# A change to a kernel

A Trainium2 kernel in Tile for eight cores. Each change is traced through the code before it is run; then its result is given, and at the end why.

## The inputs

From the reference program:

~~~python
kernel_name = 'mk_seq_preln_d2_jaxref_r4_d866c9'
~~~

The reference program's inputs, by name, type and shape, before any split over the cores:

~~~text
L0_attn_x: bfloat16 [16, 512, 256]
L0_attn_w_qkv: bfloat16 [256, 768]
L0_attn_b_qkv: bfloat16 [768]
L0_attn_w_out: bfloat16 [256, 256]
L0_attn_b_out: bfloat16 [256]
L0_ffn_U1: bfloat16 [256, 64]
L0_ffn_V1: bfloat16 [64, 1024]
L0_ffn_b1: bfloat16 [1024]
L0_ffn_U2: bfloat16 [1024, 64]
L0_ffn_V2: bfloat16 [64, 256]
L0_ffn_b2: bfloat16 [256]
L1_attn_Wqkv: bfloat16 [16, 48]
L1_attn_bqkv: bfloat16 [48]
L1_attn_Wr: bfloat16 [256, 256]
L1_attn_br: bfloat16 [256]
L1_ffn_w_up: bfloat16 [1024, 256]
L1_ffn_w_down: bfloat16 [256, 1024]
~~~

## The kernel

This version passes the check below. Parts that the changes do not touch are left out, as marked.

~~~python
import numpy as np
from concourse import mybir
from concourse.kernels.custom_comms.operand import get_peer_info
from concourse.libnrt import ArmIdentity
F32 = mybir.dt.float32
BF = mybir.dt.bfloat16
ACT = mybir.ActivationFunctionType
ALU = mybir.AluOpType
AX = mybir.AxisListType
SEQ = ("core_a", "core_b", "hbm")
def input_shard_spec():
    return {"L0_attn_x": (SEQ, None, None)}
SWITCH = 0.5
WINDOW = 0.4
# ... lines 15 to 30 stand in the diff
    def run(self, *streams):
        live = []
        def start(gen, serial, t, prio):
            st = [gen, serial, t, None, t, False, prio]
            if advance(st):
                live.append(st)
        def advance(st):
            while True:
                try:
                    r = next(st[0])
                except StopIteration:
                    return False
# ... lines 43 to 49 stand in the diff
                    grant(st, r)
                elif r[0] == "pipe":
                    st[5] = r[1]
                    if not r[1]:
                        st[2] = max(st[2], st[4])
                elif r[0] == "unlock":
                    self.held[r[1]] -= 1
                    self.done["free", r[1]] = st[2]
                elif r[0] == "done":
                    self.done[r[1]] = self.last if not st[1] else st[4]
                else:
                    start(r[1], r[2], self.last if not st[1] else st[4], st[6] + 0.1)
        def grant(st, r):
            if r[0] == "lock":
# ... lines 64 to 70 stand in the diff
            clk = {}
            pen = 0
            for e, c in st[3]:
                eng = e[0]
                if eng == "A" and len(e) > 1 and self.table not in (None, e):
                    c += 1.28
                    pen = SWITCH
# ... lines 78 to 83 left out
        while live:
            moved = False
            cand = []
            for st in live:
# ... lines 88 to 96 left out
                cand.append((*plan(st), st))
# ... lines 98 to 100 left out
            first = min(c[0] for c in cand) + WINDOW
            b, t, clk, st = max((c for c in cand if c[0] <= first), key=lambda c: (c[3][6], -c[0]))
            self.clk.update(clk)
            for e, c in st[3]:
                if e[0] == "A" and len(e) > 1:
# ... lines 106 to 116 left out
def ac(n, k=1, psum=True):
    return k * (0.055 if psum else 0.095) + n * 0.000833
def dv(n, k=1, rate=1):
    return k * 0.067 + n / 960 / rate
class K:
    def __init__(self, tc, ins, outs):
        self.tc, self.nc, self.ins, self.out = tc, tc.nc, ins, outs[0]
    def load(self):
        nc, ins, cp = self.nc, self.ins, self.cp
        sp, ac = nc.sync, nc.scalar
# ... lines 127 to 141 left out
        ident = nc.inline_tensor(np.eye(128, dtype=np.float32), name="ident_c")
        self.idf = cp.tile([128, 128], F32, name="idf")
        self.ident = cp.tile([128, 128], BF, name="ident")
        ldx(0, 0, sp)
        ac.dma_start(out=self.idf[:], in_=ident[:, :])
# ... lines 147 to 150 left out
        ac.dma_start(out=self.bq0[:], in_=ins["L0_attn_b_qkv"][:].partition_broadcast(128))
# ... lines 152 to 154 left out
        self.wdT = cp.tile([128, 8, 256], BF, name="wdT")
        sp.dma_start_transpose(out=self.wuT[:], in_=ins["L1_ffn_w_up"][:, :])
        sp.dma_start_transpose(out=self.wdT[:], in_=ins["L1_ffn_w_down"][:, :])
        self.mhalf = cp.tile([128, 4], F32, name="mhalf")
        nc.gpsimd.memset(self.mhalf[:], -0.5)
        self.phalf = cp.tile([128, 4], F32, name="phalf")
        nc.gpsimd.memset(self.phalf[:], 0.5)
        self.ones1 = cp.tile([1, 512], BF, name="ones1")
        nc.gpsimd.memset(self.ones1[:], 1.0)
        self.QK = {s: cp.tile([128, 4, 2, 16, 32], BF, name=f"QK{s}") for s in range(2)}
# ... lines 165 to 176 left out
        self.V = {}
# ... lines 178 to 180 left out
        self.QT = {s: cp.tile([128, 4, 2, 512], BF, name=f"QT{s}") for s in range(2)}
        self.AT = {s: cp.tile([128, 4, 256], BF, name=f"AT{s}") for s in range(2)}
        xt = {s: cp.tile([128, 4, 256], F32, name=f"X{s}") for s in range(2)}
        self.X = {(k, s): xt[s] for k in range(3) for s in range(2)}
        self.xnT = {s: cp.tile([128, 2, 512], BF, name=f"xnT{s}") for s in range(2)}
        self.atT = {s: cp.tile([128, 2, 512], BF, name=f"atT{s}") for s in range(2)}
        self.PT = {s: cp.tile([65, 512], BF, name=f"PT{s}") for s in range(2)}
        self.QTT = {s: cp.tile([65, 512], BF, name=f"QTT{s}") for s in range(2)}
        self.H = {s: self.QK[s][:].rearrange("p a b c d -> p (a b c d)").rearrange("p (f n) -> p f n", f=8) for s in range(2)}
# ... lines 190 to 196 left out
    def load2(self):
        nc, ins, cp = self.nc, self.ins, self.cp
        sp = nc.sync
# ... lines 200 to 215 left out
        self.U1 = mat("L0_ffn_U1", 256, 64)
        self.V1 = cp.tile([65, 1024], BF, name="V1")
        sp.dma_start(out=self.V1[0:64, :], in_=ins["L0_ffn_V1"][:, :])
        sp.dma_start(out=self.V1[64:65, :], in_=ins["L0_ffn_b1"][:].rearrange("(o n) -> o n", o=1))
        self.U2 = mat("L0_ffn_U2", 1024, 64)
        self.V2 = cp.tile([65, 256], BF, name="V2")
        sp.dma_start(out=self.V2[0:64, :], in_=ins["L0_ffn_V2"][:, :])
        sp.dma_start(out=self.V2[64:65, :], in_=ins["L0_ffn_b2"][:].rearrange("(o n) -> o n", o=1))
# ... lines 224 to 227 left out
        for qk in range(2):
# ... lines 229 to 238 left out
            for r2 in range(2):
                t = cp.tile([128, 128], BF, name=f"bd{qk}{r2}")
                nc.gpsimd.memset(t[:], 0.0)
                for hh in range(4):
                    sp.dma_start(
                        out=t[64 * r2 + 16 * hh:64 * r2 + 16 * hh + 16, 32 * hh:32 * hh + 16],
                        in_=W[:, 16 * qk:16 * qk + 16],
                    )
                self.bd[qk, r2] = t
        self.bdv = cp.tile([128, 128], BF, name="bdv")
        nc.gpsimd.memset(self.bdv[:], 0.0)
        for h in range(8):
            sp.dma_start(out=self.bdv[16 * h:16 * h + 16, 16 * h:16 * h + 16], in_=W[:, 32:48])
        self.bv = cp.tile([128, 16], BF, name="bv")
        sp.dma_start(out=self.bv[:], in_=bq[32:48].partition_broadcast(128))
        self.Wr = mat("L1_attn_Wr", 256, 256)
        self.br = row("L1_attn_br", 256)
    def qk_ones(self, s):
        self.nc.gpsimd.memset(self.QK[s][:, :, 0, :, 16:32], 0.25)
        self.nc.gpsimd.memset(self.QK[s][:, :, 1, :, 16:32], 1.0)
    def tern_sum(self):
        nc = self.nc
        self.tsum = self.cp.tile([128, 2], F32, name="tsum")
        for i, w in enumerate((self.wuT, self.wdT)):
# ... lines 263 to 266 left out
    def tern(self):
        nc, cp = self.nc, self.cp
        ps = self.ps.tile([128, 512], F32, name="mm", tag="mm")
        nc.tensor.matmul(ps[:, 0:2], lhsT=self.onesf[:], rhs=self.tsum[:], start=True, stop=True)
        thr = cp.tile([128, 2], F32, name="thr")
        nthr = cp.tile([128, 2], F32, name="nthr")
        nc.vector.tensor_scalar(thr[:], ps[:, 0:2], 0.5 / (1024 * 256), None, op0=ALU.mult)
        nc.vector.tensor_scalar(nthr[:], ps[:, 0:2], -0.5 / (1024 * 256), None, op0=ALU.mult)
        neg = self.y[:].rearrange("p a b -> p (a b)")
        for i, w in enumerate((self.wuT, self.wdT)):
            wf = w[:].rearrange("p a b -> p (a b)")
            nc.vector.tensor_scalar(neg, wf, nthr[:, i:i + 1], None, op0=ALU.is_lt)
# ... lines 279 to 284 stand in the diff
        n = b - a
        mv = wk.tile([128, 4, 2], F32, name="mv", tag="mv", bufs=4)
        st = wk.tile([128, 4, 6], F32, name="st", tag="st", bufs=4)
        yield ("pipe", True)
        for it in range(a, b):
            yield [("V", 0.34)]
            nc.vector.bn_stats(st[:, it - a, :], src(it))
        yield ("pipe", False)
        yield [("V", 0.08 * n)]
        for it in range(a, b):
            nc.vector.bn_aggr(mv[:, it - a, :], st[:, it - a, :])
        rs = wk.tile([128, 4], F32, name="rs", tag="rs", bufs=4)
        if act:
            yield [("Ars", 0.1)]
            nc.scalar.activation(rs[:, 0:n], mv[:, 0:n, 1], ACT.Abs_reciprocal_sqrt, bias=self.eps[:, 0:1])
        else:
            yield [("P", 0.4 + n * 0.24 * (1 if extra is None else 2))]
            nc.gpsimd.tensor_scalar(rs[:, 0:n], mv[:, 0:n, 1], 1e-5, None, op0=ALU.add)
            nc.gpsimd.tensor_tensor(rs[:, 0:n], rs[:, 0:n], self.mhalf[:, 0:n], op=ALU.pow)
            if extra is not None:
                a_ = self.rms(mv, rs, n)
                yield [("V", 0.6)]
                rs = extra(a_, rs, n)
        nb = wk.tile([128, 4], F32, name="nb", tag="nb", bufs=4)
        yield [("V", 0.08)]
        nc.vector.scalar_tensor_tensor(
# ... lines 311 to 339 stand in the diff
        nc.gpsimd.tensor_tensor(a[:, 0:n], mv[:, 0:n, 1], self.phalf[:, 0:n], op=ALU.pow)
        nc.gpsimd.tensor_tensor(a[:, 0:n], a[:, 0:n], rs[:, 0:n], op=ALU.mult)
        return a
    def qkv0(self, s, fast=False):
        nc, wk = self.nc, self.wk
        if fast:
            nc.gpsimd.tensor_scalar(
                self.bq0[:, 256:512], self.bq0[:, 256:512], -2.0, 0.0, op0=ALU.mult, op1=ALU.add
            )
# ... lines 349 to 365 stand in the diff
                        start=kt == 0, stop=fast and kt == 1,
                    )
                if not fast:
# ... lines 369 to 390 stand in the diff
                if fast and qk == 0:
# ... lines 392 to 403 stand in the diff
            for qk, o in ((0, 16), (1, 19)):
                n_, l_ = nrm[:, :, 16 * qk:16 * qk + 16], lo[:, :, 16 * qk:16 * qk + 16]
                sl = [QK[:, :, qk, :, o + j] for j in range(3)]
                if step == 0:
                    nc.vector.tensor_copy(sl[0], n_)
                elif step == 1:
                    nc.vector.tensor_tensor(l_, n_, sl[0], op=ALU.subtract)
                elif step == 2:
# ... lines 412 to 434 stand in the diff
        (384, ((3, 3, 1), (2, 2, 2))),
    )
    BASE = (0, 384, 896, 1280)
    OFF = {
        (1, 1): 0, (0, 0): 128, (0, 1): 256, (0, 2): 384, (0, 3): 512, (1, 2): 640, (1, 3): 768,
        (3, 3): 896, (2, 2): 1024, (2, 3): 1152,
    }
    CS = ((0,), (1, 2))
    def sc_mm(self, t, s, g, hh, c, rows):
        QT, r0 = self.QT[s], 32 * hh
        off = 0
        for jb, q0, nq in self.CH[c][1]:
            w = 128 * nq
            self.nc.tensor.matmul(
                t[:, off:off + w],
                lhsT=QT[r0:r0 + rows, g, 1, 128 * jb:128 * jb + 128],
                rhs=QT[r0:r0 + rows, g, 0, 128 * q0:128 * q0 + w],
                start=off == 0, stop=True, skip_group_check=True,
            )
            off += w
    def newP(self, l, s, g):
        self.P[l, s, g] = self.pp.tile([128, 4, 1280], BF, name="P", tag="P")
    def dens(self):
        nc = self.nc
        todo = [(s, g, c, hh) for s in range(2) for g in range(4) for c in range(3) for hh in range(4)]
        ahead = []
        def issue():
            s, g, c, hh = todo[len(ahead)]
            t = self.sp.tile([128, 512], F32, name="sc", tag="den", bufs=2)
            self.sc_mm(t, s, g, hh, c, 22)
            ahead.append(t)
        for i, (s, g, c, hh) in enumerate(todo):
            while len(ahead) < min(i + 2, len(todo)):
                s2, g2 = todo[len(ahead)][0:2]
                if len(ahead) > i and ("QT", s2, g2) not in self.w.done:
                    break
                yield ("need", ("QT", s2, g2), 0.2)
                issue()
            n = self.CH[c][0]
            yield [("Ars", ac(n))]
            if (0, s, g) not in self.P:
                self.newP(0, s, g)
            nc.scalar.activation(
                self.P[0, s, g][:, hh, self.BASE[c]:self.BASE[c + 1]], ahead[i][:, 0:n], ACT.Abs_reciprocal_sqrt,
                bias=self.eps[:, 1:2],
# ... lines 480 to 491 stand in the diff
            self.sc_mm(t, s, g, hh, c, 16)
            ahead.append(t)
        for i, (s, g, half, c, hh) in enumerate(todo):
            yield ("need", ("D", s, g, c), 0.2)
            while len(ahead) < min(i + 3, len(todo)) and ("QT", todo[len(ahead)][0], todo[len(ahead)][1]) in self.w.done:
                issue()
            n = self.CH[c][0]
            P = self.P[0, s, g]
            yield [("V", dv(n))]
            v = P[:, hh, self.BASE[c]:self.BASE[c + 1]]
            nc.vector.tensor_tensor(v, ahead[i][:, 0:n], v, op=ALU.mult)
            if (c, hh) not in ((0, 2), (2, 2)):
                continue
            a, b = (0, 384) if half == 0 else (384, 1280)
            yield [("V", dv(1536, 1, 2) if half == 0 else dv(2688, 1, 2))]
            if half:
                v = P[:, 3, a:b]
                nc.gpsimd.tensor_tensor(v, v, v, op=ALU.mult)
                v = P[:, 0:3, a:b]
            else:
                v = P[:, :, a:b]
            nc.vector.tensor_tensor(v, v, v, op=ALU.mult)
            yield [("V", dv(1536 if half == 0 else 2688, 1, 4))]
            nc.vector.tensor_scalar(v, v, SMAX * 4, None, op0=ALU.min)
            yield ("done", ("T", s, g, half, 0))
            if half:
                v = P[:, 3, a:b]
# ... lines 519 to 526 stand in the diff
        v = P[:, :, o:o + 256]
        nc.gpsimd.affine_select(
            out=v, in_=v, pattern=[[0, 8], [1, 128]], compare_op=ALU.is_gt if strict else ALU.is_ge,
            fill=1.0 if strict else 0.0, base=0, channel_multiplier=-1,
        )
    def pv(self, l, s, g, half):
        nc, wk = self.nc, self.wk
        yield [("P", 1.25)]
        self.diag(self.P[l, s, g], half, l == 1)
        if l == 1:
            for e in (2, 4)[1 - s:]:
                yield ("need", ("V1", s, e), 0.2)
        yield ("lock", "O")
        yield [("T", 0.4 + 0.6 * half)]
        V = self.V[l, s]
        O = self.op.tile([128, 2, 4, 17], F32, name="O", tag="O")
        first = True
        if l == 1:
            for i in range(2):
                it = 2 * half + i
                for jb in range(it + 1, 4):
                    nc.tensor.matmul(
                        O[:, i, :, :].rearrange("p h d -> p (h d)"), lhsT=self.onesP[:],
                        rhs=V[:, jb, 4 * g:4 * g + 4, :].rearrange("p h d -> p (h d)"),
                        start=first, stop=True, skip_group_check=True,
                    )
                    first = False
        for hh in range(4):
            h = 4 * g + hh
            P = self.P[l, s, g][:, hh, :]
            for i in range(2):
                it = 2 * half + i
                for jb in range(it + 1):
                    o = self.OFF[jb, it]
                    nc.tensor.matmul(
                        O[:, i, hh, :], lhsT=P[:, o:o + 128], rhs=V[:, jb, h, :],
                        start=first, stop=True, skip_group_check=True,
# ... lines 564 to 566 left out
        rl = self.norm(O, s, g, 2 * half, 2)
        nc.gpsimd.tensor_scalar(
            self.ok[:, 8 * l + 4 * s + g, 8 * half:8 * half + 8], rl[:, 0:2, :].rearrange("p a b -> p (a b)"),
            1.0 / LIMIT, None, op0=ALU.is_ge,
        )
        yield ("unlock", "O")
        yield ("done", ("pv", l, s, g, half))
    def norm(self, O, s, g, a, n):
        nc, wk = self.nc, self.wk
        rl = wk.tile([128, 4, 4], F32, name="rl", tag="rl", bufs=3)
        nc.vector.reciprocal(rl[:, 0:n, :], O[:, :, :, 16])
        nc.vector.tensor_tensor(
            self.AT[s][:, a:a + n, 64 * g:64 * g + 64].rearrange("p t (h d) -> p t h d", d=16), O[:, :, :, 0:16],
            rl[:, 0:n, :].unsqueeze(3).to_broadcast([128, n, 4, 16]), op=ALU.mult,
        )
        return rl
    def ex(self, s, g, half):
        nc = self.nc
        for k in range(1 + half):
            yield ("need", ("T", s, g, half, k if half else 1), 0.15)
            P = self.P[0, s, g]
            v = P[:, 2 * k:2 * k + 2, 384:1280] if half else P[:, :, 0:384]
            yield [("Aexp", ac(1536 if half == 0 else 1792, 1, False))]
            nc.scalar.activation(v, v, ACT.Exp, scale=0.25, bias=self.shift[:])
# ... lines 591 to 622 stand in the diff
        return self.oproj(s, self.Wr, self.br, self.X[1, s], self.X[2, s], halves)
    def up(self, s, its, mm, act, tab):
        nc = self.nc
        H = self.H[s]
# ... lines 627 to 719 stand in the diff
        def extra(a, rs, n):
            nc.vector.tensor_scalar(a[:, 0:n], a[:, 0:n], 1e-8, None, op0=ALU.add)
            nc.vector.reciprocal(a[:, 0:n], a[:, 0:n])
            nc.vector.tensor_tensor(a[:, 0:n], a[:, 0:n], rs[:, 0:n], op=ALU.mult)
            return a
        yield from self.ln(lambda it: X[:, it, :], s, extra, its=its)
        H = self.H[s]
        def mm(dst, f, c, n, st):
            for kt in range(2):
                nc.tensor.matmul(
                    dst, lhsT=self.wuT[:, kt, 128 * f:128 * f + 128], rhs=self.xnT[s][:, kt, c:c + n],
                    start=st and kt == 0, stop=kt == 1, skip_group_check=True,
                )
        yield from self.up(s, its, mm, ACT.Gelu, "Ag1")
        for it in range(*its):
            yield ("spawn", self.down(s, it), True)
# ... lines 736 to 765 stand in the diff
        QT, V = self.QT[s], self.V[l, s]
        for g in range(4):
            O = self.op.tile([128, 4, 4, 17], F32, name="O", tag="O")
            first = True
            for it in range(4):
                w = 128 * (it + 1)
                nk = w if l == 0 else 512
                for hh in range(4):
                    r0 = 32 * hh
                    t = self.sp.tile([128, 512], F32, name="sc", tag="dd", bufs=3)
                    nc.tensor.matmul(
                        t[:, 0:w], lhsT=QT[r0:r0 + 16, g, 0, 128 * it:w], rhs=QT[r0:r0 + 16, g, 1, 0:w],
# ... lines 778 to 780 left out
                    if l == 0:
                        t2 = self.sp.tile([128, 512], F32, name="sc", tag="den", bufs=2)
                        nc.tensor.matmul(
                            t2[:, 0:w], lhsT=QT[r0:r0 + 22, g, 0, 128 * it:w], rhs=QT[r0:r0 + 22, g, 1, 0:w],
# ... lines 785 to 787 left out
                        nc.scalar.activation(R[:, 0:w], t2[:, 0:w], ACT.Abs_reciprocal_sqrt, bias=self.eps[:, 1:2])
                        nc.vector.tensor_tensor(S[:, 0:w], t[:, 0:w], R[:, 0:w], op=ALU.mult)
                        nc.vector.tensor_tensor(S[:, 0:w], S[:, 0:w], S[:, 0:w], op=ALU.mult)
# ... lines 791 to 800 left out
                    nc.vector.tensor_reduce(out=m[:], in_=S[:, 0:nk], axis=AX.X, op=ALU.max)
                    nm = sl.tile([128, 1], F32, name="nm", tag="nm")
                    nc.vector.tensor_scalar(nm[:], m[:], -0.25, None, op0=ALU.mult)
                    P = sl.tile([128, 512], BF, name="Pb", tag="Pb")
                    nc.scalar.activation(P[:, 0:nk], S[:, 0:nk], ACT.Exp, scale=0.25, bias=nm[:])
                    pt = self.ps.tile([128, 4, 128], BF, name="tp", tag="mm")
                    for jb in range(nk // 128):
                        nc.tensor.transpose(pt[:, jb, :], P[:, 128 * jb:128 * jb + 128], self.ident[:])
                    PT = sl.tile([128, 4, 128], BF, name="PTs", tag="PTs")
# ... lines 810 to 829 left out
    def flag(self):
        nc, wk = self.nc, self.wk
        okm = wk.tile([128, 1], F32, name="okm", bufs=1)
        nc.vector.tensor_reduce(out=okm[:], in_=self.ok[:].rearrange("p a b -> p (a b)"), axis=AX.X, op=ALU.min)
        ps = self.ps.tile([128, 512], F32, name="mm", tag="mm")
# ... lines 835 to 843 left out
    def send(self, cc, sem, s, its):
# ... lines 845 to 874 left out
    def flags(self, cc, sem):
        nc, wk = self.nc, self.wk
# ... lines 877 to 879 left out
        fm = wk.tile([1, 1], F32, name="fm", bufs=1)
        nc.vector.tensor_reduce(out=fm[:], in_=self.fls[:].rearrange("p a b -> p (a b)"), axis=AX.X, op=ALU.min)
        self.fi = self.cp.tile([1, 1], mybir.dt.int32, name="fi")
        nc.vector.tensor_copy(self.fi[:], fm[:])
    def again(self, rv):
        nc, tc = self.nc, self.tc
        with tc.If(rv < TRIG), tc.sbuf_pool(name="ev", bufs=1) as ev:
            with tc.sbuf_pool(name="sl", bufs=2) as self.sl:
                self.redo()
            every = ev.tile([128, 8, 2048], BF, name="every")
            mine = self.y[:].rearrange("p t d -> p (t d)")
            with tc.collective(replica_groups=[list(range(8))], shared_outs=[every[:]], sems=1) as cc:
# ... lines 892 to 895 left out
    def exps(self, order):
        for s, g, half in order:
            yield from self.ex(s, g, half)
    def att1(self, s, its, cs):
        half = its[0] // 2
        for g in range(4):
            for e in (2, 4)[1 - s:its[1] // 2]:
# ... lines 903 to 910 stand in the diff
        halves = range(its[0] // 2, its[1] // 2)
        for h in halves:
            for g in range(4):
                yield ("need", ("pv", 0, s, g, h), 0.2)
        yield from self.oproj0(s, halves)
        yield from self.ffn0(s, its)
        cs = [c for h in halves for c in self.CS[h]]
        yield ("spawn", self.att1(s, its, cs), False)
        yield from self.qkv1(s, its)
    def chain1(self, s, its):
        halves = range(its[0] // 2, its[1] // 2)
        for h in halves:
            for g in range(4):
                yield ("need", ("pv", 1, s, g, h), 0.2)
        yield from self.oproj1(s, halves)
        yield ("need", "tern", 0)
        yield from self.ffn1(s, its)
        for it in range(*its):
            yield ("need", ("y", s, it), 0.1)
        yield [("P", 0.1)]
        self.send(self.cc, self.cc.sems[s + its[0] // 2], s, its)
    def terns(self):
        yield ("need", ("D", 1, 3, 2), 0.0)
        yield [("A", 3.6)]
        self.tern_sum()
        yield ("need", ("pv", 1, 0, 0, 0), 0.0)
        yield [("V", 3.0)]
        self.tern()
        yield ("done", "tern")
    def flagss(self):
        for s in range(2):
            for g in range(4):
                for h in range(2):
                    yield ("need", ("pv", 1, s, g, h), 3.0)
        yield [("V", 0.4)]
        self.flags(self.cc, self.cc.sems[3])
# ... lines 947 to 957 stand in the diff
            w.run(
                (self.qkv0(0, True), True, 3.2, 9),
                (self.qkv0(1), True, 5.2, 8),
                (self.chain0(0, W), True, 0, 7.8),
                (self.chain0(1, A), True, 0, 7.7),
# ... lines 963 to 967 left out
                (self.chain1(1, A), True, 0, 6),
                (self.chain1(1, B), True, 0, 8.6),
                (self.terns(), True, 0, 1),
                (self.flagss(), True, 0, 2),
            )
# ... lines 973 to 978 stand in the diff
            tc.psum_pool(name="ps", bufs=2) as self.ps,
            tc.psum_pool(name="sp", bufs=2) as self.sp,
            tc.psum_pool(name="op", bufs=1) as self.op,
        ):
          with tc.sbuf_pool(name="pp", bufs=9) as self.pp:
# ... lines 984 to 989 left out
~~~

## The check

Each version is built for the chip and then run in the instruction-level simulator with its race detector on. The run must end, and the outputs must be finite and agree with the reference within bounds. A version can fail by a data race, a semaphore race, a deadlock, NaN or inf, wrong values, a read of memory that it has not written, or a refusal by the build. The simulator fills memory that was never written with NaN and refuses most reads of bytes that still belong to an earlier tile. Tile gives a tile its slot at its first write; tiles of one tag take their slots in the order in which the code first writes them, while other ready work may be reordered; a deadlock over slots is found when the kernel is built. The race detector takes semaphore waits and drains, with what follows from them, as order. Queue order serves between TensorE's matmuls and transposes, except in the row-tile case below; on another engine it does not order a compute instruction's write after an earlier compute instruction's read, whatever the distance. It also counts as data races, when nothing orders them, two engines on one PSUM bank and 32-partition quadrant, reads included; two matmuls from different row tiles of one tiling mode into one bank and quadrant; and two Pool instructions in which different Q7 cores both read or both write the same 16 partitions, the cores being counted from each operand's start partition. A wait on an engine's compute instruction covers its earlier compute instructions. Most reads of SBUF or PSUM bytes last written under another tensor's name are refused, padding included.

## Change 1, to the kernel above

~~~diff
--- before.py
+++ after.py
@@ -15,16 +15,20 @@
 SHIFT = 87.0
 SMAX = 174.0
 TRIG = 128
+BUFS = {"mm": 2, "den": 2, "dd": 3}
 MANUAL = {mybir.EngineType.Activation, mybir.EngineType.PE, mybir.EngineType.DVE}
 LIMIT = float(np.exp(SMAX - SHIFT - 0.5))
 class Weave:
-    def __init__(self):
+    def __init__(self, banks):
         self.clk = {}
         self.done = {}
         self.table = None
         self.held = {}
-        self.cap = {"O": 1, "mm": 1, "dd": 2}
+        self.cap = {"O": 1}
+        self.banks = banks
     def blocked(self, r):
+        if r[0] == "bank":
+            return not self.banks
         if r[0] == "lock":
             return self.held.get(r[1], 0) >= self.cap[r[1]]
         return r[1] not in self.done
@@ -43,7 +47,7 @@
                 if isinstance(r, list):
                     st[3] = r
                     return True
-                if r[0] in ("need", "lock"):
+                if r[0] in ("need", "lock", "bank"):
                     if self.blocked(r):
                         st[3] = r
                         return True
@@ -64,7 +68,7 @@
                 self.held[r[1]] = self.held.get(r[1], 0) + 1
                 if self.cap[r[1]] == 1:
                     st[2] = max(st[2], self.done.get(("free", r[1]), 0.0))
-            else:
+            elif r[0] == "need":
                 st[2] = max(st[2], self.done[r[1]] + r[2])
         def plan(st):
             t = st[2]
@@ -279,6 +283,22 @@
             nc.vector.scalar_tensor_tensor(
                 out=wf, in0=wf, scalar=thr[:, i:i + 1], in1=neg, op0=ALU.is_gt, op1=ALU.subtract
             )
+    def pieces(self, jobs):
+        held = []
+        n = 0
+        jobs = list(jobs)
+        while n < len(jobs) or held:
+            while n < len(jobs) and (not held or (len(held) < 2 and self.banks)):
+                yield ("bank",)
+                shape, dtype, pre, post = jobs[n]
+                tag = self.banks.pop()
+                p = (self.ps if tag == "mm" else self.sp).tile(shape, dtype, name="bk", tag=tag, bufs=BUFS[tag])
+                yield from pre(p)
+                held.append((p, tag, post))
+                n += 1
+            p, tag, post = held.pop(0)
+            yield from post(p)
+            self.banks.insert(0, tag)
     def ln(self, src, s, extra=None, act=False, its=(0, 4)):
         nc, wk = self.nc, self.wk
         a, b = its
@@ -311,29 +331,31 @@
             out=nb[:, 0:n], in0=mv[:, 0:n, 0], scalar=-1.0, in1=rs[:, 0:n], op0=ALU.mult, op1=ALU.mult
         )
         xn = wk.tile([128, 4, 256], BF, name="xn", tag="xn", bufs=2)
-        for half in range(n // 2):
-            yield ("lock", "mm")
-            yield ("pipe", True)
-            pt = self.ps.tile([128, 2, 2, 128], BF, name="tp", tag="mm")
-            for i2 in (1, 0):
-                k = 2 * half + i2
-                it = a + k
-                yield [("A", 0.3) if i2 and act else ("P", 0.55) if i2 else ("V", 0.3), ("T", 0.25)]
-                if i2 and act:
-                    nc.scalar.activation(
-                        xn[:, it, :], src(it), ACT.Identity, scale=rs[:, k:k + 1], bias=nb[:, k:k + 1]
-                    )
-                else:
-                    (nc.gpsimd if i2 else nc.vector).tensor_scalar(
-                        xn[:, it, :], src(it), rs[:, k:k + 1], nb[:, k:k + 1], op0=ALU.mult, op1=ALU.add
-                    )
-                for kt in range(2):
-                    nc.tensor.transpose(pt[:, kt, i2, :], xn[:, it, 128 * kt:128 * kt + 128], self.ident[:])
-            c = 128 * a + 256 * half
-            yield ("pipe", False)
-            yield [("V", 0.4)]
-            nc.vector.tensor_copy(self.xnT[s][:, :, c:c + 256], pt[:].rearrange("p k i c -> p k (i c)"))
-            yield ("unlock", "mm")
+        yield ("pipe", True)
+        for k in (1, 0, 3, 2)[:n]:
+            it = a + k
+            yield [("A", 0.3) if k % 2 and act else ("P", 0.55) if k % 2 else ("V", 0.3)]
+            if k % 2 and act:
+                nc.scalar.activation(xn[:, it, :], src(it), ACT.Identity, scale=rs[:, k:k + 1], bias=nb[:, k:k + 1])
+            else:
+                (nc.gpsimd if k % 2 else nc.vector).tensor_scalar(
+                    xn[:, it, :], src(it), rs[:, k:k + 1], nb[:, k:k + 1], op0=ALU.mult, op1=ALU.add
+                )
+        yield ("pipe", False)
+        def job(half):
+            def pre(pt):
+                yield [("T", 0.5)]
+                for i2 in range(2):
+                    for kt in range(2):
+                        nc.tensor.transpose(
+                            pt[:, kt, i2, :], xn[:, a + 2 * half + i2, 128 * kt:128 * kt + 128], self.ident[:]
+                        )
+            def post(pt):
+                c = 128 * a + 256 * half
+                yield [("V", 0.36)]
+                nc.vector.tensor_copy(self.xnT[s][:, :, c:c + 256], pt[:].rearrange("p k i c -> p k (i c)"))
+            return [128, 2, 2, 128], BF, pre, post
+        yield from self.pieces(job(h) for h in range(n // 2))
     def rms(self, mv, rs, n):
         nc = self.nc
         a = self.wk.tile([128, 4], F32, name="ra", tag="ra", bufs=2)
@@ -349,17 +371,9 @@
         yield from self.ln(lambda it: self.x[:, 4 * s + it, :], s, act=fast)
         nrm = wk.tile([128, 4, 32], F32, name="nrm", tag="nrm", bufs=2)
         QK, V = self.QK[s], self.V[0, s]
-        sqs = {}
-        def reduce(it):
-            nc.vector.tensor_reduce(
-                out=nrm[:, it, :], in_=sqs[it][:].rearrange("p q h d -> p (q h) d"), axis=AX.X, op=ALU.add
-            )
-        yield ("pipe", True)
-        for it in range(4):
-            for c, (o, n) in enumerate(((0, 512), (512, 256))):
-                yield [("T", n * 0.0018), ("V", 0.35 * (2 - c))] if fast else [
-                    ("T", n * 0.003), *([] if c else [("V", 0.35)]), ("A", 0.27)]
-                p = self.ps.tile([128, 512], F32, name="mm", tag="mm")
+        def job(it, c, o, n):
+            def pre(p):
+                yield [("T", n * (0.0018 if fast else 0.003))]
                 for kt in range(2):
                     nc.tensor.matmul(
                         p[:, 0:n], lhsT=self.xnT[s][:, kt, 128 * it:128 * it + 128], rhs=self.wqkv[:, kt, o:o + n],
@@ -369,22 +383,32 @@
                     nc.tensor.matmul(
                         p[:, 0:n], lhsT=self.ones1[:, 0:128], rhs=self.bqkv[:, o:o + n], start=False, stop=True
                     )
+            def post(p):
                 pv = p[:, 0:n].rearrange("p (h d) -> p h d", d=16)
                 bv = self.bq0[:, o:o + n].rearrange("p (h d) -> p h d", d=16)
                 if c == 0 and fast:
+                    yield [("V", 0.7)]
                     nc.vector.tensor_tensor(QK[:, it, 0, :, 0:16], pv[:, 0:16, :], bv[:, 0:16, :], op=ALU.add)
                     nc.vector.scalar_tensor_tensor(
                         out=QK[:, it, 1, :, 0:16], in0=pv[:, 16:32, :], scalar=-2.0, in1=bv[:, 16:32, :],
                         op0=ALU.mult, op1=ALU.add,
                     )
                 elif c == 0:
+                    yield [("V", 0.35)]
                     nc.vector.tensor_copy(QK[:, it, 0, :, 0:16], pv[:, 0:16, :])
+                    yield [("A", 0.27)]
                     nc.scalar.mul(QK[:, it, 1, :, 0:16], pv[:, 16:32, :], -2.0)
                 elif fast:
+                    yield [("V", 0.35)]
                     nc.vector.tensor_tensor(V[:, it, :, 0:16], pv[:, 0:16, :], bv[:, 0:16, :], op=ALU.add)
                 else:
+                    yield [("A", 0.27)]
                     nc.scalar.copy(V[:, it, :, 0:16], pv[:, 0:16, :])
-            sq = sqs[it] = wk.tile([128, 2, 16, 16], F32, name="sq", tag="sq", bufs=2)
+                if c == 0:
+                    yield ("spawn", norms(it), True)
+            return [128, 512], F32, pre, post
+        def norms(it):
+            sq = wk.tile([128, 2, 16, 16], F32, name="sq", tag="sq", bufs=2)
             yield [("P", 0.65)] if fast else [("P", 1.3)]
             for qk in range(2):
                 v = QK[:, it, qk, :, 0:16]
@@ -392,12 +416,14 @@
                     nc.scalar.activation(sq[:, qk, :, :], v, ACT.Square)
                 else:
                     nc.gpsimd.tensor_tensor(sq[:, qk, :, :], v, v, op=ALU.mult)
-            if it:
-                yield [("V", 0.6)]
-                reduce(it - 1)
-        yield ("pipe", False)
-        yield [("V", 0.6)]
-        reduce(3)
+            yield [("V", 0.6)]
+            nc.vector.tensor_reduce(
+                out=nrm[:, it, :], in_=sq[:].rearrange("p q h d -> p (q h) d"), axis=AX.X, op=ALU.add
+            )
+            yield ("done", ("nrm", s, it))
+        yield from self.pieces(job(it, c, o, n) for it in range(4) for c, (o, n) in enumerate(((0, 512), (512, 256))))
+        for it in range(4):
+            yield ("need", ("nrm", s, it), 0.1)
         lo = wk.tile([128, 4, 32], F32, name="lo", tag="lo", bufs=2)
         yield [("V", 1.2)]
         for step in range(4):
@@ -412,23 +438,25 @@
                     nc.vector.tensor_copy(sl[1], l_)
                 else:
                     nc.vector.tensor_tensor(sl[2], l_, sl[1], op=ALU.subtract)
-        yield ("pipe", True)
-        for g in range(4):
-            alt = not fast or g % 2
-            yield [("T", 0.9), ("A", 0.9) if alt else ("V", 0.6)]
-            pt = self.ps.tile([128, 2, 512], BF, name="tp", tag="mm")
-            for qk in range(2):
-                for it in range(4):
-                    nc.tensor.transpose(
-                        pt[:, qk, 128 * it:128 * it + 128],
-                        QK[:, it, qk, 4 * g:4 * g + 4, :].rearrange("p h d -> p (h d)"), self.ident[:],
-                    )
-            if alt:
-                nc.scalar.copy(self.QT[s][:, g, :, :], pt[:])
-            else:
-                nc.vector.tensor_copy(self.QT[s][:, g, :, :], pt[:])
-            yield ("done", ("QT", s, g))
-        yield ("pipe", False)
+        def tjob(g):
+            def pre(pt):
+                yield [("T", 0.9)]
+                for qk in range(2):
+                    for it in range(4):
+                        nc.tensor.transpose(
+                            pt[:, qk, 128 * it:128 * it + 128],
+                            QK[:, it, qk, 4 * g:4 * g + 4, :].rearrange("p h d -> p (h d)"), self.ident[:],
+                        )
+            def post(pt):
+                alt = not fast or g % 2
+                yield [("A", 0.9) if alt else ("V", 0.6)]
+                if alt:
+                    nc.scalar.copy(self.QT[s][:, g, :, :], pt[:])
+                else:
+                    nc.vector.tensor_copy(self.QT[s][:, g, :, :], pt[:])
+                yield ("done", ("QT", s, g))
+            return [128, 2, 512], BF, pre, post
+        yield from self.pieces(tjob(g) for g in range(4))
     CH = (
         (384, ((1, 1, 1), (0, 0, 2))),
         (512, ((0, 2, 2), (1, 2, 2))),
@@ -480,12 +508,11 @@
             )
             if hh == 3:
                 yield ("done", ("D", s, g, c))
+        self.banks += ["den"] * 2
     def dotss(self, order):
         nc = self.nc
         todo = [(s, g, half, c, hh) for s, g, half in order for c in self.CS[half] for hh in (3, 0, 1, 2)]
         ahead = []
-        yield ("lock", "dd")
-        yield ("lock", "dd")
         def issue():
             s, g, half, c, hh = todo[len(ahead)]
             t = self.sp.tile([128, 512], F32, name="sc", tag="dd", bufs=3)
@@ -519,8 +546,7 @@
                 yield [("V", dv(896, 1, 4))]
                 nc.vector.tensor_scalar(v, v, SMAX * 4, None, op0=ALU.min)
             yield ("done", ("T", s, g, half, 1))
-        yield ("unlock", "dd")
-        yield ("unlock", "dd")
+        self.banks += ["dd"] * 3
     def diag(self, P, half, strict):
         nc = self.nc
         o = 896 * half
@@ -591,32 +617,40 @@
         yield ("spawn", self.pv(0, s, g, half), True)
     def oproj(self, s, w, b, src, dst, halves=(0, 1)):
         nc = self.nc
-        for half in halves:
-            yield [("T", 0.45), ("V", 0.4)]
-            pt = self.ps.tile([128, 2, 2, 128], BF, name="tp", tag="mm")
-            for i2 in range(2):
-                for kt in range(2):
-                    nc.tensor.transpose(
-                        pt[:, kt, i2, :], self.AT[s][:, 2 * half + i2, 128 * kt:128 * kt + 128], self.ident[:]
-                    )
-            nc.vector.tensor_copy(
-                self.atT[s][:, :, 256 * half:256 * half + 256], pt[:].rearrange("p k i c -> p k (i c)")
-            )
-            yield [("T", 1.5), ("V", 0.6)]
-            p = self.ps.tile([128, 2, 256], F32, name="mm", tag="mm")
-            for i2 in range(2):
-                it = 2 * half + i2
-                for kt in range(2):
+        def tjob(half):
+            def pre(pt):
+                yield [("T", 0.5)]
+                for i2 in range(2):
+                    for kt in range(2):
+                        nc.tensor.transpose(
+                            pt[:, kt, i2, :], self.AT[s][:, 2 * half + i2, 128 * kt:128 * kt + 128], self.ident[:]
+                        )
+            def post(pt):
+                yield [("V", 0.36)]
+                nc.vector.tensor_copy(
+                    self.atT[s][:, :, 256 * half:256 * half + 256], pt[:].rearrange("p k i c -> p k (i c)")
+                )
+            return [128, 2, 2, 128], BF, pre, post
+        def job(half):
+            def pre(p):
+                yield [("T", 1.5)]
+                for i2 in range(2):
+                    it = 2 * half + i2
+                    for kt in range(2):
+                        nc.tensor.matmul(
+                            p[:, i2, :], lhsT=self.atT[s][:, kt, 128 * it:128 * it + 128], rhs=w[:, kt, :],
+                            start=kt == 0 and i2 == 0, stop=False, skip_group_check=True,
+                        )
                     nc.tensor.matmul(
-                        p[:, i2, :], lhsT=self.atT[s][:, kt, 128 * it:128 * it + 128], rhs=w[:, kt, :],
-                        start=kt == 0 and i2 == 0, stop=False, skip_group_check=True,
-                    )
-                nc.tensor.matmul(
-                    p[:, i2, :], lhsT=self.ones1[:, 0:128], rhs=b[:], start=False, stop=True, skip_group_check=True
+                        p[:, i2, :], lhsT=self.ones1[:, 0:128], rhs=b[:], start=False, stop=True, skip_group_check=True
+                    )
+            def post(p):
+                yield [("V", 0.6)]
+                nc.vector.tensor_tensor(
+                    dst[:, 2 * half:2 * half + 2, :], p[:], src[:, 2 * half:2 * half + 2, :], op=ALU.add
                 )
-            nc.vector.tensor_tensor(
-                dst[:, 2 * half:2 * half + 2, :], p[:], src[:, 2 * half:2 * half + 2, :], op=ALU.add
-            )
+            return [128, 2, 256], F32, pre, post
+        yield from self.pieces([f(h) for f in (tjob, job) for h in halves])
     def oproj0(self, s, halves=(0, 1)):
         return self.oproj(s, self.wo, self.bo, self.x[:, 4 * s:4 * s + 4, :], self.X[0, s], halves)
     def oproj1(self, s, halves=(0, 1)):
@@ -627,93 +661,114 @@
         n = 128 * (its[1] - its[0])
         c = 128 * its[0]
         k = 512 // n
-        yield ("pipe", True)
-        for f0 in range(0, 8, k):
-            yield [("T", 0.45), (tab, ac(512))]
-            p = self.ps.tile([128, 512], F32, name="mm", tag="mm")
-            for i in range(k):
-                mm(p[:, n * i:n * i + n], f0 + i, c, n, i == 0)
-            nc.scalar.activation(H[:, f0:f0 + k, c:c + n], p[:].rearrange("p (k n) -> p k n", n=n), act)
-        yield ("pipe", False)
+        def job(f0):
+            def pre(p):
+                yield [("T", 0.45)]
+                for i in range(k):
+                    mm(p[:, n * i:n * i + n], f0 + i, c, n, i == 0)
+            def post(p):
+                yield [(tab, ac(512))]
+                nc.scalar.activation(H[:, f0:f0 + k, c:c + n], p[:].rearrange("p (k n) -> p k n", n=n), act)
+            return [128, 512], F32, pre, post
+        yield from self.pieces(job(f0) for f0 in range(0, 8, k))
     def ffn0(self, s, its=(0, 4)):
         nc = self.nc
         X = self.X[0, s]
         yield from self.ln(lambda it: X[:, it, :], s, its=its)
         n, c = 128 * (its[1] - its[0]), 128 * its[0]
-        yield [("T", 0.9 * n / 512), ("V", dv(n))]
-        p = self.ps.tile([128, 512], F32, name="mm", tag="mm")
-        for kt in range(2):
-            nc.tensor.matmul(
-                p[0:64, 0:n], lhsT=self.U1[:, kt, :], rhs=self.xnT[s][:, kt, c:c + n], start=kt == 0, stop=kt == 1
-            )
-        nc.vector.tensor_copy(self.PT[s][0:64, c:c + n], p[0:64, 0:n])
         H = self.H[s]
+        def down0(p):
+            yield [("T", 0.9 * n / 512)]
+            for kt in range(2):
+                nc.tensor.matmul(
+                    p[0:64, 0:n], lhsT=self.U1[:, kt, :], rhs=self.xnT[s][:, kt, c:c + n], start=kt == 0, stop=kt == 1
+                )
+        def evac0(p):
+            yield [("V", dv(n))]
+            nc.vector.tensor_copy(self.PT[s][0:64, c:c + n], p[0:64, 0:n])
+        yield from self.pieces([([128, 512], F32, down0, evac0)])
         def mm(dst, f, c, n, st):
             nc.tensor.matmul(
                 dst, lhsT=self.V1[:, 128 * f:128 * f + 128], rhs=self.PT[s][:, c:c + n], start=st, stop=True,
                 skip_group_check=True,
             )
         yield from self.up(s, its, mm, ACT.Gelu_apprx_tanh, "Ag0")
-        yield [("T", 2.0 * n / 512), ("V", dv(n))]
-        p = self.ps.tile([128, 512], F32, name="mm", tag="mm")
-        for f in range(8):
-            nc.tensor.matmul(
-                p[0:64, 0:n], lhsT=self.U2[:, f, :], rhs=H[:, f, c:c + n], start=f == 0, stop=f == 7
-            )
-        nc.vector.tensor_copy(self.QTT[s][0:64, c:c + n], p[0:64, 0:n])
-        for half in range(its[0] // 2, its[1] // 2):
-            yield [("T", 0.6), ("V", 0.6)]
-            p = self.ps.tile([128, 2, 256], F32, name="mm", tag="mm")
-            for i2 in range(2):
-                it = 2 * half + i2
+        def down1(p):
+            yield [("T", 2.0 * n / 512)]
+            for f in range(8):
                 nc.tensor.matmul(
-                    p[:, i2, :], lhsT=self.QTT[s][:, 128 * it:128 * it + 128], rhs=self.V2[:],
-                    start=i2 == 0, stop=True, skip_group_check=True,
+                    p[0:64, 0:n], lhsT=self.U2[:, f, :], rhs=H[:, f, c:c + n], start=f == 0, stop=f == 7
                 )
-            nc.vector.tensor_tensor(
-                self.X[1, s][:, 2 * half:2 * half + 2, :], p[:], X[:, 2 * half:2 * half + 2, :], op=ALU.add
-            )
+        def evac1(p):
+            yield [("V", dv(n))]
+            nc.vector.tensor_copy(self.QTT[s][0:64, c:c + n], p[0:64, 0:n])
+        yield from self.pieces([([128, 512], F32, down1, evac1)])
+        def job(half):
+            def pre(p):
+                yield [("T", 0.5)]
+                for i2 in range(2):
+                    it = 2 * half + i2
+                    nc.tensor.matmul(
+                        p[:, i2, :], lhsT=self.QTT[s][:, 128 * it:128 * it + 128], rhs=self.V2[:],
+                        start=i2 == 0, stop=True, skip_group_check=True,
+                    )
+            def post(p):
+                yield [("V", 0.6)]
+                nc.vector.tensor_tensor(
+                    self.X[1, s][:, 2 * half:2 * half + 2, :], p[:], X[:, 2 * half:2 * half + 2, :], op=ALU.add
+                )
+            return [128, 2, 256], F32, pre, post
+        yield from self.pieces(job(h) for h in range(its[0] // 2, its[1] // 2))
     def qkv1(self, s, its=(0, 4)):
         nc = self.nc
         X = self.X[1, s]
         n, c = 128 * (its[1] - its[0]), 128 * its[0]
         yield from self.ln(lambda it: X[:, it, :], s, its=its)
-        yield ("pipe", True)
-        for g in range(4):
-            for qk in range(2):
-                yield [("T", 0.3), ("V", dv(n))]
-                p = self.ps.tile([128, 512], F32, name="mm", tag="mm")
+        V = self.V[1, s]
+        def job(g, qk):
+            def pre(p):
+                yield [("T", 0.3)]
                 nc.tensor.matmul(
                     p[:, 0:n], lhsT=self.bd[qk, g % 2][:], rhs=self.xnT[s][:, g // 2, c:c + n], start=True, stop=True
                 )
+            def post(p):
+                yield [("V", dv(n))]
                 nc.vector.tensor_scalar(self.QT[s][:, g, qk, c:c + n], p[:, 0:n], self.bb[qk][:], None, op0=ALU.add)
-            yield ("done", ("QT1", s, g, its[1]))
-        V = self.V[1, s]
-        for it in range(*its):
-            yield [("T", 0.25), ("V", 0.35)]
-            p = self.ps.tile([128, 512], F32, name="mm", tag="mm")
-            for kt in range(2):
-                nc.tensor.matmul(
-                    p[:, 128 * kt:128 * kt + 128], lhsT=self.xnT[s][:, kt, 128 * it:128 * it + 128], rhs=self.bdv[:],
-                    start=kt == 0, stop=True, skip_group_check=True,
+                if qk:
+                    yield ("done", ("QT1", s, g, its[1]))
+            return [128, 512], F32, pre, post
+        def vjob(it):
+            def pre(p):
+                yield [("T", 0.25)]
+                for kt in range(2):
+                    nc.tensor.matmul(
+                        p[:, 128 * kt:128 * kt + 128], lhsT=self.xnT[s][:, kt, 128 * it:128 * it + 128],
+                        rhs=self.bdv[:], start=kt == 0, stop=True, skip_group_check=True,
+                    )
+            def post(p):
+                yield [("V", 0.35)]
+                nc.vector.tensor_tensor(
+                    V[:, it, :, 0:16], p[:, 0:256].rearrange("p (h d) -> p h d", d=16),
+                    self.bv[:].unsqueeze(1).to_broadcast([128, 16, 16]), op=ALU.add,
                 )
-            nc.vector.tensor_tensor(
-                V[:, it, :, 0:16], p[:, 0:256].rearrange("p (h d) -> p h d", d=16),
-                self.bv[:].unsqueeze(1).to_broadcast([128, 16, 16]), op=ALU.add,
-            )
-        yield ("pipe", False)
+            return [128, 512], F32, pre, post
+        yield from self.pieces(
+            [job(g, qk) for g in range(4) for qk in range(2)] + [vjob(it) for it in range(*its)]
+        )
         yield ("done", ("V1", s, its[1]))
-    def sc1(self, s, g, c):
+    def sc1(self, s, g, cs):
         nc = self.nc
         P = self.P[1, s, g]
-        n = self.CH[c][0]
-        for hh in range(4):
-            yield [("T", 0.15), ("Aexp", ac(n))]
-            k = self.k1 = (self.k1 + 1) % 5
-            tag = ("dd", "den")[k % 2]
-            t = self.sp.tile([128, 512], F32, name="sc", tag=tag, bufs=(3, 2)[k % 2])
-            self.sc_mm(t, s, g, hh, c, 16)
-            nc.scalar.activation(P[:, hh, self.BASE[c]:self.BASE[c + 1]], t[:, 0:n], ACT.Exp, scale=0.25)
+        def job(c, hh):
+            n = self.CH[c][0]
+            def pre(t):
+                yield [("T", 0.2)]
+                self.sc_mm(t, s, g, hh, c, 16)
+            def post(t):
+                yield [("Aexp", ac(n))]
+                nc.scalar.activation(P[:, hh, self.BASE[c]:self.BASE[c + 1]], t[:, 0:n], ACT.Exp, scale=0.25)
+            return [128, 512], F32, pre, post
+        yield from self.pieces(job(c, hh) for c in cs for hh in range(4))
     def ffn1(self, s, its=(0, 4)):
         nc, wk = self.nc, self.wk
         X = self.X[2, s]
@@ -736,30 +791,30 @@
     def down(self, s, it):
         nc, wk = self.nc, self.wk
         X, H = self.X[2, s], self.H[s]
-        yield ("lock", "dd")
-        yield [("T", 1.9)]
-        p = self.sp.tile([128, 512], F32, name="sc", tag="dd", bufs=3)
-        for f in range(8):
-            hb = H[:, f, 128 * it:128 * it + 128]
-            nc.tensor.matmul(p[:, 0:256], lhsT=hb, rhs=self.wdT[:, f, :], start=f == 0, stop=f == 7,
-                             skip_group_check=True)
-            nc.tensor.matmul(p[:, 256:384], lhsT=hb, rhs=hb, start=False, stop=f == 7, skip_group_check=True)
-        junk = wk.tile([128, 128], F32, name="junk", tag="junk", bufs=2)
-        ss = wk.tile([128, 1], F32, name="ss", tag="ss", bufs=2)
-        r = wk.tile([128, 1], F32, name="rr", tag="rr", bufs=2)
-        yield [("V", 0.5)]
-        nc.vector.tensor_tensor(junk[:], p[:, 256:384], self.idf[:], op=ALU.mult)
-        nc.vector.tensor_reduce(out=ss[:], in_=junk[:], axis=AX.X, op=ALU.add)
-        nc.vector.tensor_scalar(r[:], ss[:], 1.0 / 1024, None, op0=ALU.mult)
-        yield [("P", 0.6)]
-        nc.gpsimd.tensor_tensor(r[:], r[:], self.phalf[:, 0:1], op=ALU.pow)
-        yield [("V", 0.5)]
-        nc.vector.tensor_scalar(r[:], r[:], 1e-8, None, op0=ALU.add)
-        nc.vector.reciprocal(r[:], r[:])
-        nc.vector.scalar_tensor_tensor(
-            out=self.y[:, 4 * s + it, :], in0=p[:, 0:256], scalar=r[:], in1=X[:, it, :], op0=ALU.mult, op1=ALU.add
-        )
-        yield ("unlock", "dd")
+        def pre(p):
+            yield [("T", 1.9)]
+            for f in range(8):
+                hb = H[:, f, 128 * it:128 * it + 128]
+                nc.tensor.matmul(p[:, 0:256], lhsT=hb, rhs=self.wdT[:, f, :], start=f == 0, stop=f == 7,
+                                 skip_group_check=True)
+                nc.tensor.matmul(p[:, 256:384], lhsT=hb, rhs=hb, start=False, stop=f == 7, skip_group_check=True)
+        def post(p):
+            junk = wk.tile([128, 128], F32, name="junk", tag="junk", bufs=2)
+            ss = wk.tile([128, 1], F32, name="ss", tag="ss", bufs=2)
+            r = wk.tile([128, 1], F32, name="rr", tag="rr", bufs=2)
+            yield [("V", 0.5)]
+            nc.vector.tensor_tensor(junk[:], p[:, 256:384], self.idf[:], op=ALU.mult)
+            nc.vector.tensor_reduce(out=ss[:], in_=junk[:], axis=AX.X, op=ALU.add)
+            nc.vector.tensor_scalar(r[:], ss[:], 1.0 / 1024, None, op0=ALU.mult)
+            yield [("P", 0.6)]
+            nc.gpsimd.tensor_tensor(r[:], r[:], self.phalf[:, 0:1], op=ALU.pow)
+            yield [("V", 0.5)]
+            nc.vector.tensor_scalar(r[:], r[:], 1e-8, None, op0=ALU.add)
+            nc.vector.reciprocal(r[:], r[:])
+            nc.vector.scalar_tensor_tensor(
+                out=self.y[:, 4 * s + it, :], in0=p[:, 0:256], scalar=r[:], in1=X[:, it, :], op0=ALU.mult, op1=ALU.add
+            )
+        yield from self.pieces([([128, 512], F32, pre, post)])
         yield ("done", ("y", s, it))
     def attn_max(self, l, s):
         nc, sl = self.nc, self.sl
@@ -903,8 +958,7 @@
                 yield ("need", ("QT1", s, g, e), 0.3)
             if (1, s, g) not in self.P:
                 self.newP(1, s, g)
-            for c in cs:
-                yield from self.sc1(s, g, c)
+            yield from self.sc1(s, g, cs)
             for h in range(its[0] // 2, its[1] // 2):
                 yield ("spawn", self.pv(1, s, g, h), True)
     def chain0(self, s, its):
@@ -947,11 +1001,10 @@
     def body(self):
         G = range(4)
         A, B, W = (0, 2), (2, 4), (0, 4)
-        self.k1 = 0
         self.load2()
         outs = [*(t[:, :, :] for t in self.stage.values()), self.fls[:]]
         with self.tc.collective(replica_groups=[list(range(8))], shared_outs=outs, sems=4) as self.cc:
-            w = self.w = Weave()
+            w = self.w = Weave(self.banks)
             w.clk["P"] = 11.5
             o0 = [(0, g, h) for g in G for h in (0, 1)]
             o1 = [(1, g, h) for h in (0, 1) for g in G]
@@ -973,6 +1026,7 @@
     def run(self):
         tc, nc = self.tc, self.nc
         self.P = {}
+        self.banks = ["mm", "mm"]
         with (
             tc.sbuf_pool(name="cp", bufs=1) as self.cp,
             tc.sbuf_pool(name="wk", bufs=2) as self.wk,
~~~

### Trace

1. Diff hunks in order.
 - Weave: `cap` loses "mm" and "dd". A `banks` list and a `("bank",)` request are added, and granting one only resumes the generator.
 - `pieces`: takes jobs `(shape, dtype, pre, post)`, pops a tag, makes a PSUM tile ("mm" 2, "den" 2, "dd" 3), emits `pre`, and keeps up to two jobs before it emits a `post`.
 - `ln`: normalisation is emitted first, then transposes through `pieces`.
 - `qkv0`: matmuls and evacuations are split into pre and post, `norms` is spawned per tile, and the QT transposes become jobs.
 - `dens` and `dotss`: at their ends they add 2 "den" and 3 "dd" to `banks`, and the "dd" locks go.
 - `oproj`: `tjob` (AT to atT) and `job` (atT to dst) go in one list.
 - `up`, `ffn0`, `qkv1`, `sc1` and `down` become jobs. `att1` passes `cs`, `k1` goes, and `banks` starts as two "mm".

2. PSUM space. Tags mm 2, den 2, dd 3 and "O" 1 make 8 banks, as before. The shapes fit: `[128, 2, 512]` BF is 2048 bytes, `[128, 512]` F32 is 2048 bytes. Closed by the bufs in `BUFS`, which equal those in the old calls.

3. Does the token count ever exceed the slots? `self.banks.pop()` comes before the tile, and `self.banks.insert(0, tag)` comes after `post` has emitted the last read. The den tokens appear after the loop of `dens`, where every `ahead[i]` has been read; the same holds for `dotss`. So no more than two mm, two den and three dd tiles made by `pieces` are open at once. A generator that already holds one asks for a second only if `self.banks` is non-empty, so two generators cannot each hold one while blocked on the other.

4. `tern` still takes `self.ps.tile([128, 512], F32, name="mm", tag="mm")` with no token. Formerly `("lock", "mm")` with capacity 1 kept one mm slot clear of tiles held across yields. Now both mm slots may be open when `tern` is emitted. Its matmul would then wait for a `post` emitted later; if both of those were DVE instructions and DVE kept issue order, `thr` would stand in front of them. The use of `MANUAL` is in left-out lines, and whether both slots are open depends on the weave's times. This remains a possible deadlock, not a shown one.

5. `ln`. For `n=4` the order is k = 1, 0, 3, 2; for `n=2` it is 1, 0. All of `xn[:, it, :]` that `pre` transposes, `a + 2 * half + i2`, is written before `pieces` starts. Jobs 0 and 1 are independent of each other: each copies into its own 256 columns of xnT. For its=(2,4), a=2, half=0, c=256, and `it` is 2 and 3. The indices agree.

6. `qkv0`. Jobs run (it,0),(it,1) for it 0..3. Each `pre` reads xnT and wqkv, both complete. `norms(it)` is spawned in the `post` of c=0 after QK has been written. The `need ("nrm", s, it)` lines hold the `lo` steps back until all four reductions are emitted. `tjob(g)` reads QK after those steps. In every list so far no job reads what an earlier job's `post` writes, so running `pre` ahead is harmless.

7. That property is now the question for each remaining list: does any `pre` read the product of an earlier `post` in the same list?
 - `up`: `mm` reads PT or xnT, and `post` writes H. No.
 - `ffn0`: down0/evac0, up, down1/evac1 and the final jobs are separate `pieces` calls, and each call drains `held` before returning. No.
 - `qkv1`: reads xnT, writes QT and V. No.
 - `sc1`: reads QT, writes P. No.
 - `down`: one job. No.
 - `oproj`: `job.pre` has `lhsT=self.atT[s][:, kt, 128 * it:128 * it + 128]`, which `tjob.post` writes. Yes.

8. Run `oproj` with halves (0, 1), as in chain0(0, W). The list is tjob0, tjob1, job0, job1. pre(tjob0) and pre(tjob1) are emitted and held is 2. post(tjob0) writes atT columns 0..255. Then pre(job0) reads columns 0..255: written. post(tjob1) writes 256..511, then pre(job1) reads them: written. With one bank only, the order is strictly serial. This length is safe.

9. Run it with a single half, as in chain0(1, A): `halves = range(0, 1)`. The list is `[f(h) for f in (tjob, job) for h in halves]` = tjob0, job0.
 - n=0, held empty: the bank is granted and pre(tjob0) emits four transposes into pt. n=1, len(held)=1.
 - The inner condition is `len(held) < 2 and self.banks`. With any token free it passes, and pre(job0) is emitted: two matmuls per i2 read `self.atT[1][:, kt, 0:256]`.
 - Only after that does `held.pop(0)` give tjob0, whose post writes those columns.
 In code order the read comes before the write, so Tile's tracking yields a write after a read, not the intended dependency.

10. Is atT[1] written earlier by something else? Its printed writer is the `tensor_copy` in `tjob.post`; the allocation is `cp.tile([128, 2, 512], BF, name=f"atT{s}")`. Lines 190 to 196 are left out, and no printed line gives a memset of it. chain0(1, A) is the first use of columns 0..255 of atT[1]. Those bytes have no earlier writer, and the tile itself may not yet have a slot, since a slot comes at first write.

11. Is a token free at that time? For chain0(1, A) all `("pv", 0, 1, g, 0)` must be done, so `("D", 1, 3, 0)` is past; `dens` then has only g=3, c=1 and 2 left before it adds two den tokens. chain0(0, W) may hold two at most. If every token happened to be out, this call would be serial. A second chance comes with B, `halves = range(1, 2)`, which needs pv of (1, g, 1): order `o1` puts those last, so `dotss` is practically over and up to seven tokens circulate. Columns 256..511 of atT[1] are then first read the same way. chain1(1, A) and chain1(1, B) repeat it on stale chain0 contents. For all of them to escape, `banks` would have to be empty on each occasion.

12. Weighing. The read of atT before its first write follows from the emission order in `pieces` and needs only one free token at one of several calls. The `tern` slot question needs both mm slots open with DVE readers and would be less certain. The bytes read were never written, so the refused or NaN read of atT[1] would be met first; later reads would give stale values. Forecast: the check should fail on a read of memory never written.

Verdict before the run: it reads memory that it has not written, or goes out of bounds (chance of passing: 4 in 100).

### Result

The version read memory that it had not written, or went out of bounds.

~~~text
concourse.bass_interp.WorkerFailure: Worker process crashed during simulation: 1 (exit code 1), 2 (exit code 1), 3 (exit code 1), 4 (exit code 1), 5 (exit code 1), 6 (exit code 1), 7 (exit code 1), 8 (exit code 1)
Worker 1 raised RuntimeError: Attempt to read data for sbuf tensor atT1_165 (id: 36) accessed memory that's uninitialized
(The other workers' errors are in this exception's `raised`, and on stderr.)
~~~

## Trying a fix

Steps 7, 9 and 10 found this fault. Worker 1's message names `atT1_165`, the tile `self.atT[1]`: with one half, `pieces` emits `job(0)`'s matmuls before `tjob(0)`'s post copies into it. The transposes and the matmuls need separate `pieces` calls, since each call drains `held`.

~~~diff
--- before.py
+++ after.py
@@ -651,5 +651,6 @@
                 )
             return [128, 2, 256], F32, pre, post
-        yield from self.pieces([f(h) for f in (tjob, job) for h in halves])
+        yield from self.pieces(tjob(h) for h in halves)
+        yield from self.pieces(job(h) for h in halves)
     def oproj0(self, s, halves=(0, 1)):
         return self.oproj(s, self.wo, self.bo, self.x[:, 4 * s:4 * s + 4, :], self.X[0, s], halves)
~~~

The first call returns only after every `tjob` post is emitted, so each matmul follows the copy into its columns of atT, for one half or two. Bank tokens and PSUM space stay the same, and no generator holds a token between the calls. The other job lists have no such dependence. What remains is a deadlock that the first fault could hide: `tern` takes an mm tile without a token, and three open `xn` tiles could exceed two slots. Passing is more likely than not. Chance of passing: 70 in 100.

The patched version passed the check.

The run confirms that the split calls remove the uninitialized read; the patched version was not run on a chip. The patch cures the fault by emission order, not by quieting the check. With two halves it gives up emitting the first `job`'s matmuls ahead of the last `tjob`'s copy; `pieces` stays otherwise. The slot deadlocks that the forecast feared for `tern` and `xn` did not appear in this build, which does not exclude them under other times. Contrary to the text before the run, the first fault could not have hidden them: a deadlock over slots is found when the kernel is built, and change 1 was built and ran in the simulator until its read was refused. Only the patch's own emission order could still have brought one.

## Why change 1 failed

The rule that decides the case comes from the code. `pieces` emits a second job's `pre` before the first job's `post` whenever `len(held) < 2 and self.banks`, so a job's `pre` may not read what the `post` of the job just before it in its list writes.

Before the change each half's `tensor_copy` was emitted ahead of that half's matmuls, whatever number of halves the caller passed.

A chip would be harmed (not run): nothing makes the matmul wait for the copy, so the projection would use whatever SBUF held, and in chain1 likely chain0's old values.

The trace in hindsight. The forecast was right, and by the true cause. Step 9 decided it, and step 8 rightly cleared two halves.

Step 11 rests partly on unprinted lines: a chain0 call for B on sequence 1 and the order given to `dotss` are both left out. Its competitor count names only chain0(0, W), although the `att1` that it spawns can hold up to two tokens of its own. The failure shows that a token was free at some such call. Step 10 relied on no memset in the left-out lines; the uninitialized read bears it out.

The doubt in step 4 about `tern` did not come true: the patched version keeps `tern`, the tokens and the weave's constants, and it builds and passes.

To carry over. When a pipeliner emits the next job's first part ahead of the current job's second part, check each list for a job whose first part reads what its direct predecessor's second part writes, and run the shortest list that any caller passes, because a longer one can hide the fault.
